# A change to a kernel

A Trainium2 kernel in raw Bass. Each change is traced through the code before it is run; then its result is given, and at the end why.

## The kernel

This version passes the check below. Parts that the changes do not touch are left out, as marked.

~~~python
from contextlib import ExitStack
import concourse.bass as bass
from concourse import mybir
F32 = mybir.dt.float32
BF16 = mybir.dt.bfloat16
AX = mybir.AxisListType
ALU = mybir.AluOpType
ACT = mybir.ActivationFunctionType
P = 128
def macaron_program(nc: bass.Bass, a, out):
    NB, L, D = a["u"].shape
    KT = D // P
    NT = NB * L // P
    NC = L // P
    DI, CW = a["out_proj"].shape[0], a["conv_w"].shape[1]
    NH = a["D"].shape[0]
    HD = DI // NH
    CD = a["conv_w"].shape[0]
    CT = CD // P
    XT = DI // P
    H = a["d1_w"].shape[1]
    HT = H // P
    STEPS = 4
# ... lines 24 to 27 left out
    with ExitStack() as ctx:
        def sb(name, shape, dt=F32):
            return ctx.enter_context(nc.sbuf_tensor(name, shape, dt))
        def sem(name):
# ... lines 32 to 36 left out
        bank = [x[:, :] for x in banks]
        x_sb = [sb(f"x{n}", [P, NT, D]) for n in range(3)]
        x_sb.append(x_sb[0])
        xn = sb("xn", [P, NT, D])
        xnT = sb("xnT", [P, KT, NT * P])
        ident = sb("ident", [P, P])
        ones = sb("ones", [P, P])
        avg = sb("avg", [P, P])
# ... lines 45 to 50 stand in the diff
        w_gate = sb("w_gate", [P, KT, D])
        w_agg = sb("w_agg", [P, KT, D])
        w_bc = sb("w_bc", [P, KT, D])
        w_d1 = sb("w_d1", [P, 3, KT, H], BF16)
        w_d2 = sb("w_d2", [P, 3, HT, D], BF16)
        conv_w = sb("conv_w", [P, CT, CW])
        row_gate_b = sb("row_gate_b", [1, D])
        gam = sb("gam", [P, D])
# ... lines 59 to 65 stand in the diff
            n_rows += n
        rows = sb("rows", [n_rows, P])
        cols = sb("cols", [P, n_rows])
        def col(name):
            at, n = row_at[name]
            return cols[:, at:at + n]
        OTHERS = [i for i in range(NT) if i not in LAST]
        PAIR = [[2 * g, 2 * g + 1] for g in range(PAIRS)]
        LN = [("in", LAST, EPS_LN), ("last", LAST, EPS_FFN), ("in", OTHERS, EPS_LN)]
# ... lines 75 to 79 left out
        for p, i in enumerate(ORDER):
            IN2[p] = len(LN)
            LN.append(("in", [i], EPS_LN))
            if i in LAST:
                LAST2[p] = len(LN)
                LN.append(("last", [i], EPS_FFN))
# ... lines 86 to 95 left out
        xnn = sb("xnn", [P, NB, D])
        sz = sb("sz", [P, NT, DI])
        sg, o = sz[:, :, 0:D], sz[:, :, D:2 * D]
        lastT = sb("lastT", [P, KT, NB])
        lastg = sb("lastg", [P, KT, NB])
        th = sb("th", [P, 2 * (STEPS + 1), KT, NB])
        thb = sb("thb", [P, 2 * STEPS, KT, NB])
        tg = sb("tg", [P, KT, NB])
        tr = sb("tr", [P, KT, NB])
# ... lines 105 to 111 stand in the diff
        gW = sb("gW", [P, HT])
        mgW = sb("mgW", [P, HT, NB])
# ... lines 114 to 124 stand in the diff
        rs = sb("rs", [P, NB])
        hr = sb("hr", [P, HT, NB])
        hb = sb("hb", [P, HT, NB])
        hg = sb("hg", [P, HT, NB])
        c1 = sb("c1", [P, HT])
        cv = sb("cv", [P, 3, L])
# ... lines 131 to 137 stand in the diff
        def part(q, c):
            w = (w_d1, w_d2)[q // 2][:, c, :, :].rearrange("p t n -> p (t n)")
            n = KT * H // 2
            return w[:, q % 2 * n:(q % 2 + 1) * n]
        N64 = NT * NH
        dtv = sb("dtv", [P, NT, NH])
# ... lines 144 to 155 left out
        R = sb("R", [P, 2, NH, P])
        E = sb("E", [P, 2, NH, P])
        M = E
# ... lines 159 to 165 left out
        S_first = x_sb[0][:, :, :].rearrange("p t n -> p (t n)").rearrange("p (s n) -> p s n", n=DI)
# ... lines 167 to 171 left out
        sr = sb("sr", [P, NT])
        ld_x, ld_x2, ld_rows, ld_agg, ld_gate, ld_bc, ld_aff, ld_head, ld_in, ld_conv, ld_out = map(
            sem, "ld_x ld_x2 ld_rows ld_agg ld_gate ld_bc ld_aff ld_head ld_in ld_conv ld_out".split())
        ld_d = [sem(n) for n in ("ld_d1_first", "ld_d1_second", "ld_d2_first", "ld_d2_second")]
        consts_zeroed, consts_done, rows_T, cols_ready, gamma_ready, beta_ready, out_scaled = map(
            sem, "consts_zeroed consts_done rows_T cols_ready gamma_ready beta_ready out_scaled".split())
        bn_done, ag_done, ve_done, rstd_done, nb_done, xn_last, xn_others, xn_mamba, xn2_done, xnn_done = map(
            sem, "bn_done ag_done ve_done rstd_done nb_done xn_last xn_others xn_mamba xn2_done xnn_done".split())
# ... lines 180 to 193 stand in the diff
        proj_ps, tap0_done, conv_done, xc_done, z_ps, sz_done = map(
            sem, "proj_ps tap0_done conv_done xc_done z_ps sz_done".split())
        R_done, seg_ready, E_done, M_done, G_ps, GT_done, Bt_ps, Bt_done = map(
            sem, "R_done seg_ready E_done M_done G_ps GT_done Bt_ps Bt_done".split())
        xt_ps, xt_done, xdt_done, xw_done, xD_done, st_ps, Sd_done, S_done = map(
            sem, "xt_ps xt_done xdt_done xw_done xD_done st_ps Sd_done S_done".split())
        y_ps, yoff_ps, yo_done, yd_done, xo_done, u_done, ss_done, se_done, sr_done = map(
            sem, "y_ps yoff_ps yo_done yd_done xo_done u_done ss_done se_done sr_done".split())
        uT_ps, uT_done, out_ps, x2_done, stored = map(
            sem, "uT_ps uT_done out_ps x2_done stored".split())
# ... lines 204 to 206 left out
        def as_row(v):
            return v.rearrange("(o n) -> o n", o=1)
        def every_partition(v):
            return as_row(v).to_broadcast([P, v.shape[0]])
        def all_of(n):
            return 16 * n
        STATES = [i for i in range(NT) if i % NC < NC - 1]
        Z_WITH = {1 + n: n for n in range(NT - 2)}
        TURN_WITH = {CT + 1 + i: i for i in range(NC)}
        z_bank = lambda n: 7 if n in (1, 3, 5) else 6
        STATE_WITH = {CT + 2 + n: n for n in range(NC - 1)}
# ... lines 218 to 221 left out
        def offs(p):
            return sum(i % NC > 0 for i in ORDER[:p])
        THOUGHT_AT = NB + 1
        STEP_AT = {THOUGHT_AT + 1 + s: s for s in range(STEPS)}
        @block.sync
        def _(sp):
            for i in LAST:
                sp.dma_start(x_sb[0][:, i, :], x_tiles[:, i, :]).then_inc(ld_x, 16)
            for t in range(KT):
                sp.dma_start(raw[t], a["d1_w"][t * P:(t + 1) * P, :]).then_inc(ld_d[t], 16)
            for name, n in ROWS[0::2]:
                at, _ = row_at[name]
                sp.dma_start(rows[at:at + n, :], a[name].rearrange("(t p) -> t p", p=P)).then_inc(ld_rows, 16)
            sp.dma_start(w_agg[:, :, :], a["agg_w"].rearrange("(t p) n -> p t n", p=P)).then_inc(ld_agg, 16)
            for b in range(NB):
                sp.dma_start(x_sb[0][:, NC * b:LAST[b], :], x_tiles[:, NC * b:LAST[b], :]).then_inc(ld_x2, 16)
            for h in range(2):
                rows_of = a["d2_w"][h * H // 2:(h + 1) * H // 2, :]
                sp.dma_start(raw[2 + h].rearrange("p (t n) -> p t n", n=D), rows_of.rearrange("(t p) n -> p t n", p=P)).then_inc(ld_d[2 + h], 16)
            sp.dma_start(row_gate_b[:, :], as_row(a["gate_b"])).then_inc(ld_gate, 16)
            sp.dma_start(gam[:, :], every_partition(a["out_gamma"])).then_inc(ld_aff, 16)
            sp.dma_start(bet[:, :], every_partition(a["out_beta"])).then_inc(ld_aff, 16)
            for n, name in enumerate(("dt_bias", "A_log", "D")):
# ... lines 245 to 250 stand in the diff
            for p, i in enumerate(ORDER):
                sp.wait_ge(x_done, NT + p + 1)
                sp.dma_start(out_tiles[:, i, :], x_sb[3][:, i, :]).then_inc(stored, 16)
# ... lines 254 to 262 stand in the diff
                               pattern=[[1, P]], channel_multiplier=-1).then_inc(consts_done, 1)
            pool.affine_select(out=after[:, :], in_=after[:, :], compare_op=ALU.is_gt, fill=0.0, base=0,
                               pattern=[[-1, P]], channel_multiplier=1).then_inc(consts_done, 1)
            def inv_root(dst, src, n):
                return pool.tensor_tensor(dst, src, mhalf[:, 0:1].to_broadcast([P, n]), ALU.pow)
# ... lines 268 to 271 left out
            def thought_rstd(n):
                pool.wait_ge(vs_done, n + 1)
                inv_root(rs[:, :], vs[:, :], NB).then_inc(rs_done, 1)
            def add_beta(x, part):
                pool.wait_ge(beta_ready, 1)
# ... lines 277 to 284 stand in the diff
                thought_rstd(s)
                if s == 0:
                    ln_rstd(2)
                if s == 2:
                    pool.wait_ge(xn_others, len(OTHERS))
                    for g in range(PAIRS):
                        add_beta(x_sb[0], slice(2 * g, 2 * g + 2))
            def add_xn(g):
                pair = slice(2 * g, 2 * g + 2)
                pool.wait_ge(ob_done, 2 * g + 2)
                pool.tensor_tensor(o[:, pair, :], o[:, pair, :], xn[:, pair, :], ALU.add).then_inc(o_done, 1)
# ... lines 296 to 307 left out
            def seg_moving(p):
                if p >= 2:
                    pool.wait_ge(seg_ready, p - 1)
                pool.tensor_tensor(R[:, p % 2, :, :], dA[:, ORDER[p], :].unsqueeze(2).to_broadcast([P, NH, P]),
                                   tri[:, :].unsqueeze(1).to_broadcast([P, NH, P]), ALU.mult).then_inc(R_done, 1)
            def per_head(dst, src, w):
                return pool.tensor_tensor(dst.rearrange("p (h q) -> p h q", h=NH), src.rearrange("p (h q) -> p h q", h=NH),
                                          w.unsqueeze(2).to_broadcast([P, NH, HD]), ALU.mult)
# ... lines 316 to 329 left out
            for t in range(XT):
                pool.tensor_scalar(w_out[:, t, :], w_out[:, t, :], col("norm_w")[:, t:t + 1], None, ALU.mult).then_inc(out_scaled, 1)
# ... lines 332 to 342 left out
            for p in range(NT):
# ... lines 344 to 347 left out
                if p in STEP_AT:
                    thought_rstd(STEPS + STEP_AT[p])
                if ORDER[p] % NC > 0:
                    pool.wait_ge(yo_done, offs(p) + 1)
                    pool.wait_ge(xD_done, p + 1)
                    pool.tensor_tensor(xD[:, p % 2, :], xD[:, p % 2, :], yo[:, p % 2, :], ALU.add).then_inc(xo_done, 1)
# ... lines 354 to 360 left out
                inv_root(sr[:, ORDER[p]:ORDER[p] + 1], se[:, ORDER[p]:ORDER[p] + 1], 1).then_inc(sr_done, 1)
                if p >= 2:
                    pool.wait_ge(xn2_done, p - 1)
                    add_beta(x_sb[2], slice(ORDER[p - 2], ORDER[p - 2] + 1))
            ln_rstd(IN2[NT - 1])
            def last_beta(p):
                pool.wait_ge(xn2_done, p + 1)
                add_beta(x_sb[2], slice(ORDER[p], ORDER[p] + 1))
# ... lines 369 to 384 left out
        def _(act):
            for name, n in ROWS[1::2]:
                at, _ = row_at[name]
# ... lines 388 to 393 left out
            def gate(i):
                act.wait_ge(gate_ps, i + 1)
                act.activation(sg[:, i, :], bank[(2, 3, 6, 7)[i % 4]][:, 0:D], ACT.Tanh, scale=0.5).then_inc(sg_done, 1)
# ... lines 397 to 413 left out
            def normalise_pair(g):
                at = bn_before[MAMBA[g]]
# ... lines 416 to 517 left out
        def _(pe):
            pe.wait_ge(consts_done, 3)
            pe.wait_ge(ld_rows, all_of(len(ROWS)))
            pe.transpose(bank[5][:, 0:n_rows], rows[:, :], ident[0:n_rows, 0:n_rows]).then_inc(rows_T, 1)
            def turn(r, g):
# ... lines 523 to 530 left out
                for i in PAIR[g]:
                    for t in range(KT):
                        last = pe.transpose(bank[n % 2][:, t * 2 * P + (i % 2) * P:t * 2 * P + (i % 2 + 1) * P],
                                            xn[:, i, t * P:(t + 1) * P], ident[:, :])
                last.then_inc(xnT_ps, 1)
            def gate(i):
                if i == 0:
                    pe.wait_ge(ld_gate, all_of(2))
                if i >= 4:
                    pe.wait_ge(sg_done, i - 3)
                pe.wait_ge(xnT_done, i // 2 + 1)
                dst = bank[(2, 3, 6, 7)[i % 4]][:, 0:D]
                for t in range(KT):
                    pe.matmul(dst, xnT[:, t, i * P:(i + 1) * P], w_gate[:, t, :], start=(t == 0), stop=False)
                pe.matmul(dst, ones[0:1, :], row_gate_b[:, :], start=False, stop=True).then_inc(gate_ps, 1)
            def thought_in(f):
                pe.wait_ge(xnn_done, NB * (f + 1))
                pe.wait_ge(cols_ready, 1)
                for b in range(NB):
                    for t in range(KT):
                        last = pe.matmul(bank[5][:, t * NB + b:t * NB + b + 1], xnn[:, b, t * P:(t + 1) * P], ident[:, P - 1:P],
                                         start=True, stop=True)
                last.then_inc(last_ps, 1)
            def thought_agg(f):
                pe.wait_ge(ld_agg, 16)
                pe.wait_ge(last_done, f + 1)
                for m in range(KT):
                    for t in range(KT):
                        last = pe.matmul(bank[5][:, 4 + m * NB:4 + (m + 1) * NB], w_agg[:, t, m * P:(m + 1) * P], lastg[:, t, :],
                                         start=(t == 0), stop=(t == KT - 1))
                last.then_inc(agg_ps, 1)
            def variance(n):
                pe.wait_ge(sq_done, n + 1)
                for t in range(KT):
                    last = pe.matmul(bank[5][:, 8:8 + NB], avg[:, :], sq[:, t, :], start=(t == 0), stop=(t == KT - 1))
                last.then_inc(var_ps, 1)
            def up(f, s):
                n, at = STEPS * f + s, (STEPS + 1) * f + s
                pe.wait_ge(th_done, at + 1)
                for t in range(KT):
                    last = pe.matmul(bank[5][:, 8:8 + NB], avg[:, :], th[:, at, t, :], start=(t == 0), stop=(t == KT - 1))
                last.then_inc(mean_ps, 1)
# ... lines 573 to 577 left out
                for m in range(HT):
                    if f == 0 and m == HT // 2:
                        variance(n)
                    for c in range(3):
                        for t in range(KT):
                            moving = tp[:, t, :, 0:(TC if n == 0 else NB)]
                            last = pe.matmul(bank[4][:, m * 3 * TC:m * 3 * TC + width], w_d1[:, c, t, m * P:(m + 1) * P], moving,
                                             start=(c == 0 and t == 0), stop=(c == 2 and t == KT - 1))
                last.then_inc(h_ps, 1)
            def down(f, s):
                n = STEPS * f + s
                pe.wait_ge(h_lo, n + 1)
                if n == 0:
                    pe.wait_ge(w_lo, 4)
                for m in range(KT):
                    for c in range(3):
                        for t in range(HT):
                            last = pe.matmul(bank[5][:, 16 + m * 3 * NB:16 + (m + 1) * 3 * NB], w_d2[:, c, t, m * P:(m + 1) * P],
# ... lines 596 to 617 stand in the diff
            for s in range(STEPS):
                up(0, s)
                if s >= 2:
# ... lines 621 to 631 stand in the diff
            pe.wait_ge(ld_in, 16)
            def dt_products():
                base = DI + CD
                pe.wait_ge(xnT_done, 2 * PAIRS)
                for i in range(NT):
                    for t in range(KT):
                        last = pe.matmul(bank[5][:, i * NH:(i + 1) * NH], xnT[:, t, i * P:(i + 1) * P], w_in[:, t, base:base + NH],
                                         start=(t == 0), stop=(t == KT - 1))
                last.then_inc(dt_ps, 1)
            def project(n):
                b, ct = divmod(n, CT)
# ... lines 643 to 648 left out
                for t in range(KT):
                    last = pe.matmul(bank[(2, 3, 4)[n % 3]], w_in[:, t, DI + ct * P:DI + (ct + 1) * P], xnT[:, t, b * L:(b + 1) * L],
                                     start=(t == 0), stop=(t == KT - 1))
                last.then_inc(proj_ps, 1)
            def gate_z(n):
                if n in (6, 7):
                    pe.wait_ge(sz_done, n)
                elif n >= 2:
                    pe.wait_ge(sz_done, n - 1)
                i = Z_ORDER[n]
                for t in range(KT):
                    last = pe.matmul(bank[z_bank(n)], xnT[:, t, i * P:(i + 1) * P], w_in[:, t, 0:DI],
                                     start=(t == 0), stop=(t == KT - 1))
                last.then_inc(z_ps, 1)
            def sums():
                pe.wait_ge(dA_done, 1)
                moving = dA[:, :, :].rearrange("p t h -> p (t h)")
                pe.matmul(bank[5][:, 0:N64], tri[:, :], moving, start=True, stop=True)
                pe.matmul(bank[5][:, N64:2 * N64], ones[:, :], moving, start=True, stop=True).then_inc(cs_ps, 1)
            def turn_x(i):
                pe.wait_ge(xc_done, CT * (i // NC + 1) - 1)
                if i >= 2:
                    pe.wait_ge(xt_done, i - 1)
                for t in range(XT):
                    last = pe.transpose(bank[i % 2][:, t * P:(t + 1) * P], xc[:, t, i * P:(i + 1) * P], ident[:, :])
                last.then_inc(xt_ps, 1)
                if i in STATES:
# ... lines 676 to 680 left out
                    pe.transpose(bank[5][:, 0:P], xc[:, XT, i * P:(i + 1) * P], ident[:, :]).then_inc(Bt_ps, 1)
# ... lines 682 to 689 left out
            for n in range(NB * CT):
# ... lines 691 to 709 left out
            def segments(p):
# ... lines 711 to 713 left out
                for j in range(2):
                    last = pe.matmul(bank[2 + j], after[:, :], R[:, p % 2, :, :].rearrange("p h l -> p (h l)")[:, j * 512:(j + 1) * 512],
                                     start=True, stop=True)
                last.then_inc(seg_ready, 1)
            def b_by_c(p):
                tok = slice(ORDER[p] * P, (ORDER[p] + 1) * P)
                if p == 0:
# ... lines 721 to 728 stand in the diff
            def from_state(p):
                i = ORDER[p]
                if i % NC > 0:
                    pe.wait_ge(S_done, STATES.index(i - 1) + 1)
                    if offs(p) >= 1:
# ... lines 734 to 739 stand in the diff
                pe.wait_ge(xdt_done, p + 1)
                if p >= 1:
                    pe.wait_ge(yd_done, p)
                else:
                    pe.wait_ge(sz_done, NT)
                for h in range(NH):
                    last = pe.matmul(bank[6][:, h * HD:(h + 1) * HD], M[:, p % 2, h, :], xdt[:, p % 2, h * HD:(h + 1) * HD],
                                     start=True, stop=True)
                last.then_inc(y_ps, 1)
            def turn_u(p):
                pe.wait_ge(u_done, p + 1)
                if p >= 2:
                    pe.wait_ge(xnT2_done, p - 1)
                elif p == 1:
                    pe.wait_ge(uT_done, 1)
                for t in range(XT):
                    last = pe.transpose(bank[0][:, t * P:(t + 1) * P], yd[:, p % 2, t * P:(t + 1) * P], ident[:, :])
                last.then_inc(uT_ps, 1)
# ... lines 758 to 769 stand in the diff
                i = ORDER[p]
                pe.wait_ge(xn2_done, p + 1)
                pe.wait_ge(uT_done, min(p + 2, NT))
                for t in range(KT):
                    last = pe.transpose(bank[0][:, t * P:(t + 1) * P], xn[:, i, t * P:(t + 1) * P], ident[:, :])
                last.then_inc(xnT2_ps, 1)
# ... lines 776 to 783 stand in the diff
                    pe.matmul(bank[1][:, 0:D], xnT[:, t, tok], w_gate[:, t, :], start=(t == 0), stop=False)
                pe.matmul(bank[1][:, 0:D], ones[0:1, :], row_gate_b[:, :], start=False, stop=True).then_inc(gate2_ps, 1)
            segments(0)
            b_by_c(0)
            for p in range(NT):
# ... lines 789 to 793 left out
                if p in STEP_AT:
                    up(1, STEP_AT[p])
# ... lines 796 to 799 left out
                    thought_agg(1)
                if p in STEP_AT:
                    variance(STEPS + STEP_AT[p])
                within_chunk(p)
                if p >= 2:
# ... lines 805 to 820 stand in the diff
        def _(dve):
            def ln_stats(k, src, wait):
                tiles = LN_TILES[k]
                at = bn_before[k]
                for n, i in enumerate(tiles):
                    wait(i)
                    dve.bn_stats(bn[:, at + n, :], src(n, i)).then_inc(bn_done, 1)
                for n, i in enumerate(tiles):
                    dve.wait_ge(bn_done, at + n + 1)
                    dve.bn_aggr(mv[:, at + n, :], bn[:, at + n, :]).then_inc(ag_done, 1)
                dve.wait_ge(ag_done, bn_before[k + 1])
                dve.tensor_scalar(ve[:, at:bn_before[k + 1]], mv[:, at:bn_before[k + 1], 1], LN_EPS[k], None, ALU.add).then_inc(ve_done, 1)
            def normalise(k, n, src, dst):
                at = bn_before[k] + n
                return dve.tensor_scalar(dst, src, mv[:, at, 0:1], rstd[:, at:at + 1], ALU.subtract, ALU.mult)
# ... lines 836 to 839 left out
            wide = lambda v: v.unsqueeze(2).to_broadcast([P, v.shape[1], NB])
            def without_high(q):
                dve.wait_ge(w_hi, q + 1)
                dve.tensor_tensor(raw[q], raw[q], part(q, 0), ALU.subtract).then_inc(w_left, 1)
            def low(q):
                dve.wait_ge(w_mid, q + 1)
                dve.tensor_tensor(part(q, 2), raw[q], part(q, 1), ALU.subtract).then_inc(w_lo, 1)
            def columns():
# ... lines 848 to 850 left out
                at, _ = row_at["pn_gamma"]
                both = cols[:, at:at + 2 * KT].rearrange("p (c t) -> p t c", c=2)
                dve.tensor_copy(tp[:, :, 0, NB:TC], both).then_inc(gb_parts, 1)
                dve.wait_ge(gb_parts, 1)
                dve.tensor_tensor(gb_rest[:, :, :], both, tp[:, :, 0, NB:TC], ALU.subtract).then_inc(gb_parts, 1)
# ... lines 856 to 858 left out
                dve.tensor_tensor(tp[:, :, 2, NB:TC], gb_rest[:, :, :], tp[:, :, 1, NB:TC], ALU.subtract).then_inc(gb_parts, 2)
            def thought_start(f):
                dve.wait_ge(last_ps, f + 1)
                dve.tensor_tensor(lastT[:, :, :], bank[5][:, 0:KT * NB].rearrange("p (t b) -> p t b", t=KT), wide(col("in_gamma")),
                                  ALU.mult).then_inc(last_mid, 1)
                dve.wait_ge(last_mid, f + 1)
                dve.tensor_tensor(lastg[:, :, :], lastT[:, :, :], wide(col("in_beta")), ALU.add).then_inc(last_done, 1)
            def thought_first(f):
                dve.wait_ge(agg_ps, f + 1)
                at = (STEPS + 1) * f
                dve.tensor_tensor(th[:, at, :, :], bank[5][:, 4:4 + KT * NB].rearrange("p (t b) -> p t b", t=KT), wide(col("agg_b")),
                                  ALU.add).then_inc(th_done, 1)
            def step_parts(f, s):
                n, at = STEPS * f + s, (STEPS + 1) * f + s
                now = th[:, at, :, :]
                dve.wait_ge(th_done, at + 1)
                dve.tensor_tensor(tg[:, :, :], now, wide(col("pn_gamma")), ALU.mult).then_inc(tg_done, 1)
# ... lines 876 to 880 left out
                dve.tensor_tensor(tr[:, :, :], tg[:, :, :], tp[:, :, 0, 0:NB], ALU.subtract).then_inc(t_left, 1)
# ... lines 882 to 884 left out
                dve.tensor_tensor(tp[:, :, 2, 0:NB], tr[:, :, :], tp[:, :, 1, 0:NB], ALU.subtract).then_inc(t_lo, 1)
            def step_mean(f, s):
                n, at = STEPS * f + s, (STEPS + 1) * f + s
                now = th[:, at, :, :]
# ... lines 889 to 891 left out
                dve.tensor_tensor(dc[:, :, :], now, mu[:, :].unsqueeze(1).to_broadcast([P, KT, NB]), ALU.subtract).then_inc(dc_done, 1)
                dve.wait_ge(dc_done, n + 1)
                dve.tensor_tensor(sq[:, :, :], dc[:, :, :], dc[:, :, :], ALU.mult).then_inc(sq_done, 1)
                dve.tensor_tensor(thb[:, n, :, :], now, wide(col("d2_b")), ALU.add).then_inc(thb_done, 1)
                by_mean = mu[:, :].unsqueeze(1).to_broadcast([P, HT, NB])
                if n > 0:
                    dve.tensor_tensor(mgW[:, :, :], wide(gW[:, :]), by_mean, ALU.mult).then_inc(mgW_done, 1)
            def step_variance(n):
                dve.wait_ge(var_ps, n + 1)
                dve.tensor_scalar(vs[:, :], bank[5][:, 8:8 + NB], EPS_FFN, None, ALU.add).then_inc(vs_done, 1)
            def step_hidden(n):
                by_mean = mu[:, :].unsqueeze(1).to_broadcast([P, HT, NB])
                dve.wait_ge(h_ps, n + 1)
                hidden = bank[4][:, 0:HT * 3 * TC].rearrange("p (m r) -> p m r", m=HT)
                if n == 0:
                    both = hidden[:, :, :].rearrange("p m (c j) -> p m j c", c=3)
                    dve.tensor_reduce(gW[:, :], both[:, :, NB, :], AX.X, ALU.add).then_inc(gW_done, 1)
                    dve.tensor_reduce(c1[:, :], both[:, :, NB + 1, :], AX.X, ALU.add).then_inc(c1_done, 1)
                    dve.wait_ge(gW_done, 1)
                    dve.tensor_tensor(mgW[:, :, :], wide(gW[:, :]), by_mean, ALU.mult).then_inc(mgW_done, 1)
                    dve.wait_ge(c1_done, 1)
                    dve.tensor_tensor(c1[:, :], c1[:, :], col("d1_b"), ALU.add).then_inc(c1_done, 1)
# ... lines 914 to 916 left out
                dve.tensor_reduce(hs[:, :, :], here, AX.X, ALU.add).then_inc(hs_done, 1)
                dve.wait_ge(hs_done, n + 1)
                dve.wait_ge(mgW_done, n + 1)
                dve.tensor_tensor(hc[:, :, :], hs[:, :, :], mgW[:, :, :], ALU.subtract).then_inc(hc_done, 1)
                dve.wait_ge(hc_done, n + 1)
                dve.wait_ge(rs_done, n + 1)
                dve.tensor_tensor(hr[:, :, :], hc[:, :, :], rs[:, :].unsqueeze(1).to_broadcast([P, HT, NB]), ALU.mult).then_inc(hr_done, 1)
                dve.wait_ge(hr_done, n + 1)
                dve.wait_ge(c1_done, 2)
                dve.tensor_tensor(hb[:, :, :], hr[:, :, :], wide(c1[:, :]), ALU.add).then_inc(hb_done, 1)
            def step_gelu(n):
                dve.wait_ge(gelu_done, n + 1)
                if n >= 1:
                    dve.wait_ge(d2_ps, n)
                dve.tensor_copy(hp[:, :, 0, :], hg[:, :, :]).then_inc(h_hi, 1)
                dve.wait_ge(h_hi, n + 1)
                dve.tensor_tensor(hrest[:, :, :], hg[:, :, :], hp[:, :, 0, :], ALU.subtract).then_inc(h_left, 1)
# ... lines 934 to 936 left out
                dve.tensor_tensor(hp[:, :, 2, :], hrest[:, :, :], hp[:, :, 1, :], ALU.subtract).then_inc(h_lo, 1)
            def step_end(f, s):
                n, at = STEPS * f + s, (STEPS + 1) * f + s
                dve.wait_ge(d2_ps, n + 1)
                dve.tensor_reduce(dsum[:, :, :], bank[5][:, 16:16 + KT * 3 * NB].rearrange("p (t c b) -> p t b c", t=KT, c=3),
                                  AX.X, ALU.add).then_inc(dsum_done, 1)
# ... lines 943 to 969 stand in the diff
                                         op0=ALU.add, op1=ALU.mult).then_inc(ob_done, 1)
            def out_centred(k):
                for n, i in enumerate(LN_TILES[k]):
                    dve.scalar_tensor_tensor(out=o[:, i, :], in0=o[:, i, :], scalar=mv[:, bn_before[k] + n, 0:1], in1=gam[:, :],
                                             op0=ALU.subtract, op1=ALU.mult).then_inc(og_done, 1)
            def out_added(f, before, k):
                dve.wait_ge(rstd_done, k + 1)
                for n, i in enumerate(LN_TILES[k]):
                    dve.wait_ge(og_done, NT * f + before + n + 1)
                    dve.wait_ge(xb_done, before // 2 + 1 if f == 0 else PAIRS + before + n + 1)
                    at = bn_before[k] + n
                    dve.scalar_tensor_tensor(out=x_sb[2 * f + 1][:, i, :], in0=o[:, i, :], scalar=rstd[:, at:at + 1],
                                             in1=x_sb[2 * f][:, i, :], op0=ALU.mult, op1=ALU.add).then_inc(x_done, 1)
            tiles_of = lambda t: lambda n, i: t[:, i, :]
            x = x_sb[0]
            ln_stats(0, tiles_of(x), lambda i: dve.wait_ge(ld_x, all_of(NB)))
# ... lines 986 to 997 left out
            for s in range(STEPS):
# ... lines 999 to 1005 left out
                if s == 1:
                    dve.wait_ge(ld_aff, all_of(2))
                    dve.tensor_scalar(bet[:, :], bet[:, :], 0.5, None, ALU.mult).then_inc(beta_ready, 1)
                    dve.tensor_scalar(gam[:, :], gam[:, :], 0.5, None, ALU.mult).then_inc(gamma_ready, 1)
                step_hidden(s)
                if s == 0:
                    low(2)
                step_gelu(s)
                if s == 0:
                    low(3)
                    ln_stats(2, tiles_of(x), lambda i: dve.wait_ge(ld_x2, all_of(NB)))
# ... lines 1017 to 1024 stand in the diff
                    dve.wait_ge(sg_done, i + 1)
                    gated(i)
            def out_stats(g):
                ln_stats(OUT1[g], tiles_of(o), lambda i: dve.wait_ge(o_done, g + 1))
            def out_pair(g):
                out_added(0, 2 * g, OUT1[g])
                ln_stats(MAMBA[g], tiles_of(x_sb[1]), lambda i: dve.wait_ge(x_done, i + 1))
            def mamba_bias(g):
                at = bn_before[MAMBA[g]]
                dve.wait_ge(rstd_done, MAMBA[g] + 1)
                dve.scalar_tensor_tensor(out=nb[:, 2 * g:2 * g + 2], in0=mv[:, at:at + 2, 0], scalar=-1.0, in1=rstd[:, at:at + 2],
                                         op0=ALU.mult, op1=ALU.mult).then_inc(nb_done, 1)
# ... lines 1037 to 1057 left out
            by_tile = lambda v: v.unsqueeze(1).to_broadcast([P, NT, NH])
            flat = lambda v: v[:, :, :].rearrange("p t h -> p (t h)")
            def dt_start():
                dve.wait_ge(ld_head, all_of(3))
                dve.wait_ge(dt_ps, 1)
                dve.tensor_tensor(dtv[:, :, :], bank[5][:, 0:N64].rearrange("p (t h) -> p t h", t=NT), by_tile(head_par[:, 0, :]),
                                  ALU.add).then_inc(dt_v, 1)
                dve.wait_ge(dt_v, 1)
                dve.scalar_tensor_tensor(out=flat(dtn), in0=flat(dtv), scalar=-1.0, in1=flat(dtv), op0=ALU.mult, op1=ALU.min).then_inc(dt_n, 1)
            def dt_end():
                dve.wait_ge(dt_l, 1)
                dve.scalar_tensor_tensor(out=flat(dt), in0=flat(dtv), scalar=0.0, in1=flat(dtl), op0=ALU.max, op1=ALU.add).then_inc(dt_done, 1)
                dve.wait_ge(dt_done, 1)
                dve.wait_ge(ea_done, 1)
                dve.scalar_tensor_tensor(out=dA[:, :, :], in0=dt[:, :, :], scalar=-1.0, in1=by_tile(ea[:, :]), op0=ALU.mult,
                                         op1=ALU.mult).then_inc(dA_done, 1)
            heads = lambda v: v.rearrange("p (h q) -> p h q", h=NH)
            def convolve(n):
                b, ct = divmod(n, CT)
                dve.wait_ge(tap0_done, n + 1)
                for k in range(1, CW):
# ... lines 1079 to 1081 left out
                    dve.scalar_tensor_tensor(out=dst, in0=bank[(2, 3, 4)[n % 3]][:, 0:L - k], scalar=conv_w[:, ct, CW - 1 - k:CW - k],
                                             in1=dst, op0=ALU.mult, op1=ALU.add).then_inc(conv_done, 1)
            def sums():
# ... lines 1085 to 1087 left out
                dve.tensor_tensor(flat(rest), bank[5][:, N64:2 * N64], flat(cs), ALU.subtract).then_inc(rest_done, 2)
# ... lines 1089 to 1095 left out
            def advance(n):
                i = STATES[n]
                if i % NC > 0:
                    dve.wait_ge(S_done, n)
                    dve.tensor_tensor(heads(Sd[:, n % 2, :]), heads(state(i - 1)), dec[:, i, :].unsqueeze(2).to_broadcast([P, NH, HD]),
                                      ALU.mult).then_inc(Sd_done, 1)
# ... lines 1102 to 1104 left out
                else:
                    dve.wait_ge(Sd_done, n - i // NC)
                    dve.tensor_tensor(state(i), Sd[:, n % 2, :], bank[7], ALU.add).then_inc(S_done, 1)
            for n in range(NB * CT):
# ... lines 1109 to 1115 left out
                if n == CT:
                    dve.wait_ge(exps_done, 2)
                    dve.tensor_tensor(flat(wd), flat(erest), flat(dt), ALU.mult).then_inc(wd_done, 1)
# ... lines 1119 to 1127 left out
            def masked(p):
# ... lines 1129 to 1131 left out
                dve.tensor_tensor(GT[:, p % 2, :], bank[1][:, 0:P], tri[:, :], ALU.mult).then_inc(GT_done, 1)
            def weights(p):
                dve.wait_ge(E_done, p + 1)
                dve.wait_ge(GT_done, p + 1)
                dve.tensor_tensor(M[:, p % 2, :, :], E[:, p % 2, :, :], GT[:, p % 2, :].unsqueeze(1).to_broadcast([P, NH, P]), ALU.mult)\
                   .then_inc(M_done, 1)
            def residual(p):
# ... lines 1139 to 1145 stand in the diff
                i = ORDER[p]
                normalise_group(IN2[p], x_sb[2], xn2_done)
                if p in LAST2:
                    ln_stats(LAST2[p], tiles_of(xn), lambda i: dve.wait_ge(xn2_done, p + 1))
                    dve.wait_ge(rstd_done, LAST2[p] + 1)
                    normalise(LAST2[p], 0, xn[:, i, :], xnn[:, p, :]).then_inc(xnn_done, 1)
            def gated_2(g):
                for p in (2 * g, 2 * g + 1):
                    dve.wait_ge(sg2_done, p + 1)
# ... lines 1155 to 1159 left out
            for p in range(NT):
                i, j = ORDER[p], p % 2
                step = STEP_AT.get(p)
# ... lines 1163 to 1172 left out
                if i % NC > 0:
                    dve.wait_ge(yoff_ps, offs(p) + 1)
                    if offs(p) == 0:
                        dve.wait_ge(S_done, len(STATES))
                    elif offs(p) >= 2:
                        dve.wait_ge(xo_done, offs(p) - 1)
                    dve.tensor_tensor(heads(yo[:, j, :]), heads(bank[7]), ecs[:, i, :].unsqueeze(2).to_broadcast([P, NH, HD]), ALU.mult)\
                       .then_inc(yo_done, 1)
                if step is not None:
                    step_variance(STEPS + step)
# ... lines 1183 to 1186 left out
                if step is not None:
                    step_hidden(STEPS + step)
                dve.wait_ge(y_ps, p + 1)
                if i % NC > 0:
                    dve.wait_ge(xo_done, offs(p) + 1)
# ... lines 1192 to 1196 left out
                dve.tensor_tensor(yd[:, j, :], bank[6], xD[:, j, :], ALU.add).then_inc(yd_done, 1)
                if step is not None:
                    step_gelu(STEPS + step)
                dve.wait_ge(yd_done, p + 1)
                dve.wait_ge(sz_done, Z_ORDER.index(i) + 1)
                dve.tensor_tensor(yd[:, j, :], yd[:, j, :], sz[:, i, :], ALU.mult).then_inc(u_done, 1)
                if p >= 1:
                    residual(p - 1)
                if p == NB:
                    next_xn(p - 1)
                dve.wait_ge(ss_done, p + 1)
# ... lines 1208 to 1216 stand in the diff
            gated_2(0)
            gated_2(1)
            out_stats_2(0)
            gated_2(2)
            out_centred(OUT2)
            out_stats_2(1)
# ... lines 1223 to 1232 left out
_SHORT = {
    "u": "L0_attn_u", "in_proj": "L0_attn_in_proj_kernel", "conv_w": "L0_attn_conv1d_weight", "conv_b": "L0_attn_conv1d_bias",
    "dt_bias": "L0_attn_dt_bias", "A_log": "L0_attn_A_log", "D": "L0_attn_D", "norm_w": "L0_attn_norm_weight",
    "out_proj": "L0_attn_out_proj_kernel", "in_gamma": "L0_ffn_in_gamma", "in_beta": "L0_ffn_in_beta", "agg_w": "L0_ffn_agg_w",
    "agg_b": "L0_ffn_agg_b", "pn_gamma": "L0_ffn_pn_gamma", "pn_beta": "L0_ffn_pn_beta", "d1_w": "L0_ffn_d1_w",
    "d1_b": "L0_ffn_d1_b", "d2_w": "L0_ffn_d2_w", "d2_b": "L0_ffn_d2_b", "bc_w": "L0_ffn_bc_w", "bc_b": "L0_ffn_bc_b",
# ... lines 1239 to 1256 left out
~~~

## The check

Each version is built for the chip and then run in the instruction-level simulator with its race detector on. The run must end, and the outputs must be finite and agree with the reference within bounds. A version can fail by a data race, a semaphore race, a deadlock, NaN or inf, wrong values, a read of memory that it has not written, or a refusal by the build. The simulator fills memory that was never written with NaN and refuses most reads of bytes that still belong to an earlier tile.

## Change 1, to the kernel above

~~~diff
--- before.py
+++ after.py
@@ -45,6 +45,7 @@
         tri = sb("tri", [P, P])
         after = sb("after", [P, P])
         mhalf = sb("mhalf", [P, 1])
+        half_row = sb("half_row", [1, P])
         zero = sb("zero", [P, 1])
         w_in = sb("w_in", [P, KT, a["in_proj"].shape[1]])
         w_out = sb("w_out", [P, XT, D])
@@ -59,7 +60,7 @@
         bet = sb("bet", [P, D])
         head_par = sb("head_par", [P, 3, NH])
         ROWS = [("in_gamma", KT), ("in_beta", KT), ("agg_b", KT), ("pn_gamma", KT), ("pn_beta", KT),
-                ("d2_b", KT), ("d1_b", HT), ("norm_w", XT), ("conv_b", CT), ("bc_b", KT)]
+                ("d2_b", KT), ("d1_b", HT), ("norm_w", XT), ("conv_b", CT)]
         row_at, n_rows = {}, 0
         for name, n in ROWS:
             row_at[name] = (n_rows, n)
@@ -105,7 +106,6 @@
         TC = NB + 2
         tp = sb("tp", [P, KT, 3, TC], BF16)
         gb_rest = sb("gb_rest", [P, KT, 2])
-        gb_mid = sb("gb_mid", [P, KT, 2])
         hp = sb("hp", [P, HT, 3, NB], BF16)
         hrest = sb("hrest", [P, HT, NB])
         mu = sb("mu", [P, NB])
@@ -114,11 +114,8 @@
         hs = sb("hs", [P, HT, NB])
         hc = sb("hc", [P, HT, NB])
         dsum = sb("dsum", [P, KT, NB])
-        bcol = sb("bcol", [P, KT, NB])
-        brest = sb("brest", [P, KT, NB])
-        bp = sb("bp", [P, 3, KT, NB], BF16)
-        identb = sb("identb", [P, P], BF16)
-        onesb = sb("onesb", [P, P], BF16)
+        row_bc_b = sb("row_bc_b", [1, D])
+        th_rep = sb("th_rep", [P, KT, NB, P])
         dc = sb("dc", [P, KT, NB])
         sq = sb("sq", [P, KT, NB])
         vs = sb("vs", [P, NB])
@@ -131,7 +128,6 @@
         flat_cv = cv[:, :, :].rearrange("p t n -> p (t n)")
         uT = flat_cv[:, 0:2 * DI].rearrange("p (s t n) -> p s t n", s=2, n=P)
         usq = flat_cv[:, 2 * DI:3 * DI]
-        bdiag = sb("bdiag", [P, 3, KT * NB, P], BF16)
         xc = sb("xc", [P, CT, NB * L])
         flat_xc = xc[:, :, :].rearrange("p t n -> p (t n)")
         raw = [flat_xc[:, q * KT * H // 2:(q + 1) * KT * H // 2] for q in range(4)]
@@ -180,14 +176,14 @@
         xnT_ps, xnT_done, gate_ps, sg_done = map(sem, "xnT_ps xnT_done gate_ps sg_done".split())
         xnT2_ps, xnT2_done, gate2_ps, sg2_done = map(sem, "xnT2_ps xnT2_done gate2_ps sg2_done".split())
         w_hi, w_left, w_mid, w_lo, gb_parts, gb_left = map(sem, "w_hi w_left w_mid w_lo gb_parts gb_left".split())
-        last_ps, last_mid, last_done, agg_ps, th_done, consts16 = map(
-            sem, "last_ps last_mid last_done agg_ps th_done consts16".split())
+        last_ps, last_mid, last_done, agg_ps, th_done = map(
+            sem, "last_ps last_mid last_done agg_ps th_done".split())
         tg_done, t_hi, t_left, t_mid, t_lo, mean_ps, mu_done, dc_done, sq_done, var_ps, vs_done, rs_done = map(
             sem, "tg_done t_hi t_left t_mid t_lo mean_ps mu_done dc_done sq_done var_ps vs_done rs_done".split())
         gW_done, c1_done, mgW_done, h_ps, hs_done, hc_done, hr_done, hb_done, gelu_done, h_hi, h_left, h_mid, h_lo = map(
             sem, "gW_done c1_done mgW_done h_ps hs_done hc_done hr_done hb_done gelu_done h_hi h_left h_mid h_lo".split())
-        d2_ps, thb_done, dsum_done, bcol_ps, bcol_done, b_hi, b_left, b_mid, b_lo, bdiag_done, bc_ps = map(
-            sem, "d2_ps thb_done dsum_done bcol_ps bcol_done b_hi b_left b_mid b_lo bdiag_done bc_ps".split())
+        d2_ps, thb_done, dsum_done, rep_done, bc_ps = map(
+            sem, "d2_ps thb_done dsum_done rep_done bc_ps".split())
         ob_done, o_done, og_done, xb_done, x_done = map(sem, "ob_done o_done og_done xb_done x_done".split())
         dt_ps, dt_v, dt_n, dt_e, dt_l, dt_done, ea_done, dA_done, cs_ps, cs_done, rest_done, exps_done, wd_done = map(
             sem, "dt_ps dt_v dt_n dt_e dt_l dt_done ea_done dA_done cs_ps cs_done rest_done exps_done wd_done".split())
@@ -245,6 +241,7 @@
                 sp.dma_start(head_par[:, n, :], every_partition(a[name])).then_inc(ld_head, 16)
             sp.dma_start(conv_w[:, :, :], a["conv_w"].rearrange("(t p) k -> p t k", p=P)).then_inc(ld_conv, 16)
             sp.dma_start(w_gate[:, :, :], a["gate_w"].rearrange("(t p) n -> p t n", p=P)).then_inc(ld_gate, 16)
+            sp.dma_start(row_bc_b[:, :], as_row(a["bc_b"])).then_inc(ld_bc, 16)
             sp.dma_start(w_bc[:, :, :], a["bc_w"].rearrange("(t p) n -> p t n", p=P)).then_inc(ld_bc, 16)
             sp.dma_start(w_in[:, :, :], a["in_proj"].rearrange("(t p) n -> p t n", p=P)).then_inc(ld_in, 16)
             sp.dma_start(w_out[:, :, :], a["out_proj"].rearrange("(t p) n -> p t n", p=P)).then_inc(ld_out, 16)
@@ -254,9 +251,9 @@
             sp.wait_ge(stored, all_of(NT))
         @block.gpsimd
         def _(pool):
-            for t, v in ((ident, 0.0), (ones, 1.0), (avg, 1.0 / D), (tri, 1.0), (after, 1.0), (mhalf, -0.5), (zero, 0.0)):
+            for t, v in ((ident, 0.0), (ones, 1.0), (avg, 1.0 / D), (tri, 1.0), (after, 1.0), (mhalf, -0.5), (zero, 0.0), (half_row, 0.5)):
                 pool.memset(t[:, :], v).then_inc(consts_zeroed, 1)
-            pool.wait_ge(consts_zeroed, 7)
+            pool.wait_ge(consts_zeroed, 8)
             pool.affine_select(out=ident[:, :], in_=ident[:, :], compare_op=ALU.not_equal, fill=1.0, base=0,
                                pattern=[[-1, P]], channel_multiplier=1).then_inc(consts_done, 1)
             pool.affine_select(out=tri[:, :], in_=tri[:, :], compare_op=ALU.is_ge, fill=0.0, base=0,
@@ -277,8 +274,6 @@
                 pool.tensor_tensor(x[:, part, :], x[:, part, :],
                                    bet[:, :].unsqueeze(1).to_broadcast([P, part.stop - part.start, D]), ALU.add).then_inc(xb_done, 1)
             pool.wait_ge(consts_done, 3)
-            pool.tensor_copy(identb[:, :], ident[:, :]).then_inc(consts16, 1)
-            pool.tensor_copy(onesb[:, :], ones[:, :]).then_inc(consts16, 1)
             ln_rstd(0)
             ln_rstd(1)
             for s in range(STEPS):
@@ -596,22 +591,13 @@
                                              hp[:, t, :, :].rearrange("p c b -> p (c b)"),
                                              start=(c == 0 and t == 0), stop=(c == 2 and t == HT - 1))
                 last.then_inc(d2_ps, 1)
-            def spread_columns(f):
-                pe.wait_ge(ld_bc, 16)
-                at = (STEPS + 1) * f + STEPS
-                pe.wait_ge(th_done, at + 1)
-                for m in range(KT):
-                    for t in range(KT):
-                        last = pe.matmul(bank[5][:, 4 + m * NB:4 + (m + 1) * NB], w_bc[:, t, m * P:(m + 1) * P], th[:, at, t, :],
-                                         start=(t == 0), stop=(t == KT - 1))
-                last.then_inc(bcol_ps, 1)
-            def spread_rows(f):
-                pe.wait_ge(bdiag_done, 3 * (f + 1))
+            def spread(f):
+                pe.wait_ge(ld_bc, all_of(2))
+                pe.wait_ge(rep_done, f + 1)
                 for b in range(NB):
                     for t in range(KT):
-                        for c in range(3):
-                            last = pe.matmul(bank[4][:, b * D + t * P:b * D + (t + 1) * P], onesb[:, :], bdiag[:, c, t * NB + b, :],
-                                             start=(c == 0), stop=(c == 2))
+                        pe.matmul(bank[4][:, b * D:(b + 1) * D], th_rep[:, t, b, :], w_bc[:, t, :], start=(t == 0), stop=False)
+                    last = pe.matmul(bank[4][:, b * D:(b + 1) * D], half_row[:, :], row_bc_b[:, :], start=False, stop=True)
                 last.then_inc(bc_ps, 1)
             thought_in(0)
             thought_agg(0)
@@ -621,11 +607,8 @@
                     turn(0, 2 * s - 4)
                     turn(0, 2 * s - 3)
                 down(0, s)
-            spread_columns(0)
-            gate(0)
-            gate(1)
-            spread_rows(0)
-            for i in range(2, NT):
+            spread(0)
+            for i in range(NT):
                 gate(i)
             turn(1, 0)
             turn(1, 1)
@@ -721,8 +704,6 @@
                     pe.wait_ge(xt_done, NT)
                 elif p >= 4:
                     pe.wait_ge(sg2_done, p - 3)
-                elif p == 3:
-                    pe.wait_ge(x2_done, 1)
                 else:
                     pe.wait_ge(GT_done, p)
                 pe.matmul(bank[1][:, 0:P], xc[:, XT, tok], xc[:, XT + 1, tok], start=True, stop=True).then_inc(G_ps, 1)
@@ -734,6 +715,8 @@
                         pe.wait_ge(yo_done, offs(p))
                     else:
                         pe.wait_ge(S_done, len(STATES))
+                    if p >= 2:
+                        pe.wait_ge(x2_done, p - 1)
                     pe.matmul(bank[7], xc[:, XT + 1, i * P:(i + 1) * P], state(i - 1), start=True, stop=True).then_inc(yoff_ps, 1)
             def within_chunk(p):
                 pe.wait_ge(M_done, p + 1)
@@ -758,12 +741,11 @@
             def project_out(p):
                 pe.wait_ge(uT_done, p + 1)
                 pe.wait_ge(out_scaled, XT)
-                if p + 2 < NT:
-                    pe.wait_ge(GT_done, p + 3)
-                else:
-                    pe.wait_ge(sg2_done, p - 1)
+                pe.wait_ge(yo_done, offs(min(p + 2, NT)))
+                if p >= 1:
+                    pe.wait_ge(x2_done, p)
                 for t in range(XT):
-                    last = pe.matmul(bank[1][:, 0:D], uT[:, p % 2, t, :], w_out[:, t, :],
+                    last = pe.matmul(bank[7][:, 0:D], uT[:, p % 2, t, :], w_out[:, t, :],
                                      start=(t == 0), stop=(t == XT - 1))
                 last.then_inc(out_ps, 1)
             def turn_xn2(p):
@@ -776,8 +758,8 @@
             def gate2(p):
                 tok = slice(ORDER[p] * P, (ORDER[p] + 1) * P)
                 pe.wait_ge(xnT2_done, p + 1)
-                if p + 1 < NT:
-                    pe.wait_ge(x2_done, p + 2)
+                if p + 3 < NT:
+                    pe.wait_ge(GT_done, p + 4)
                 else:
                     pe.wait_ge(sg2_done, p)
                 for t in range(KT):
@@ -805,16 +787,15 @@
                     turn_xn2(p - 2)
                 if p >= 1:
                     project_out(p - 1)
+                if p in STEP_AT:
+                    down(1, STEP_AT[p])
                 if p >= 2:
                     gate2(p - 2)
-                if p in STEP_AT:
-                    down(1, STEP_AT[p])
-            spread_columns(1)
             turn_u(NT - 1)
             project_out(NT - 1)
             turn_xn2(NT - 2)
+            spread(1)
             gate2(NT - 2)
-            spread_rows(1)
             turn_xn2(NT - 1)
             gate2(NT - 1)
         @block.vector
@@ -943,27 +924,11 @@
                 dve.wait_ge(dsum_done, n + 1)
                 dve.wait_ge(thb_done, n + 1)
                 dve.tensor_tensor(th[:, at + 1, :, :], dsum[:, :, :], thb[:, n, :, :], ALU.add).then_inc(th_done, 1)
-            def vector_parts(f):
-                dve.wait_ge(bcol_ps, f + 1)
-                dve.tensor_tensor(bcol[:, :, :], bank[5][:, 4:4 + KT * NB].rearrange("p (t b) -> p t b", t=KT), wide(col("bc_b")),
-                                  ALU.add).then_inc(bcol_done, 1)
-                dve.wait_ge(bcol_done, 2 * f + 1)
-                dve.tensor_scalar(bcol[:, :, :], bcol[:, :, :], 0.5, None, ALU.mult).then_inc(bcol_done, 1)
-                dve.wait_ge(bcol_done, 2 * f + 2)
-                dve.tensor_copy(bp[:, 0, :, :], bcol[:, :, :]).then_inc(b_hi, 1)
-                dve.wait_ge(b_hi, f + 1)
-                dve.tensor_tensor(brest[:, :, :], bcol[:, :, :], bp[:, 0, :, :], ALU.subtract).then_inc(b_left, 1)
-                dve.wait_ge(b_left, f + 1)
-                dve.tensor_copy(bp[:, 1, :, :], brest[:, :, :]).then_inc(b_mid, 1)
-                dve.wait_ge(b_mid, f + 1)
-                dve.tensor_tensor(bp[:, 2, :, :], brest[:, :, :], bp[:, 1, :, :], ALU.subtract).then_inc(b_lo, 1)
-            def vector_diagonals(f):
-                dve.wait_ge(b_lo, f + 1)
-                dve.wait_ge(consts16, 2)
-                for c in range(3):
-                    dve.tensor_tensor(bdiag[:, c, :, :], identb[:, :].unsqueeze(1).to_broadcast([P, KT * NB, P]),
-                                      bp[:, c, :, :].rearrange("p t b -> p (t b)").unsqueeze(2).to_broadcast([P, KT * NB, P]),
-                                      ALU.mult).then_inc(bdiag_done, 1)
+            def repeat_thought(f):
+                at = (STEPS + 1) * f + STEPS
+                dve.wait_ge(th_done, at + 1)
+                dve.tensor_scalar(th_rep[:, :, :, :], th[:, at, :, :].unsqueeze(3).to_broadcast([P, KT, NB, P]), 0.5, None,
+                                  ALU.mult).then_inc(rep_done, 1)
             def gated(i):
                 b = i // NC
                 dve.scalar_tensor_tensor(out=o[:, i, :], in0=sg[:, i, :], scalar=1.0, in1=bank[4][:, b * D:(b + 1) * D],
@@ -1017,8 +982,7 @@
                 if s == 1:
                     normalise_group(2, x, xn_others)
                 step_end(0, s)
-            vector_parts(0)
-            vector_diagonals(0)
+            repeat_thought(0)
             dve.wait_ge(bc_ps, 1)
             def gated_pair(g):
                 for i in PAIR[g]:
@@ -1139,7 +1103,7 @@
                 i = ORDER[p]
                 dve.wait_ge(out_ps, p + 1)
                 dve.wait_ge(sr_done, p + 1)
-                dve.scalar_tensor_tensor(out=x_sb[2][:, i, :], in0=bank[1][:, 0:D], scalar=sr[:, i:i + 1],
+                dve.scalar_tensor_tensor(out=x_sb[2][:, i, :], in0=bank[7][:, 0:D], scalar=sr[:, i:i + 1],
                                          in1=x_sb[1][:, i, :], op0=ALU.mult, op1=ALU.add).then_inc(x2_done, 1)
                 ln_stats(IN2[p], tiles_of(x_sb[2]), lambda i: dve.wait_ge(x2_done, p + 1))
             def next_xn(p):
@@ -1208,9 +1172,8 @@
                 dve.tensor_scalar(se[:, i:i + 1], ss[:, i:i + 1], 1.0 / DI, EPS_LN, ALU.mult, ALU.add).then_inc(se_done, 1)
                 if step is not None:
                     step_end(1, step)
+            repeat_thought(1)
             next_xn(NT - 2)
-            vector_parts(1)
-            vector_diagonals(1)
             residual(NT - 1)
             next_xn(NT - 1)
             dve.wait_ge(bc_ps, 2)
~~~

### Trace

1. The hunks in order.
 - `half_row` [1,P] added.
 - `("bc_b", KT)` leaves `ROWS`.
 - `gb_mid`, `bcol`, `brest`, `bp`, `identb`, `onesb`, `bdiag` go; `row_bc_b` [1,D] and `th_rep` [P,KT,NB,P] come.
 - Semaphores `consts16`, `bcol_*`, `b_*`, `bdiag_done` go; `rep_done` comes.
 - SP loads `row_bc_b` on `ld_bc`.
 - Pool has 8 memsets and waits `consts_zeroed` 8; the two bf16 copies go.
 - PE: `spread` replaces two functions, writing bank 4.
 - `b_by_c` loses its p == 3 branch; `from_state` gains an `x2_done` wait.
 - `project_out` moves from bank 1 to bank 7; `gate2` waits differently; `down(1,..)` moves ahead of `gate2`; the tail is reordered.
 - DVE: `repeat_thought` replaces the split into parts; `residual` reads bank 7.

2. Sizes. `bank[1][:, 0:D]`, whole-bank DI and L, and `j * 512` over NH*P give DI = 512, NH = 8. The row `b * D` in one bank with NB = 2, KT = 2 gives D = 256; L = 512, NC = 4, NT = 8 fit the printed indices. Per partition the new tiles take 512 + 1024 + 2048 = 3584 bytes. The removed ones take 16 + 16 + 16 + 24 + 256 + 256 + 3072 = 3656, so the footprint does not grow.

3. Rows. `bc_b` was the last entry, so the other `row_at` offsets hold. SP now loads 5 rows entries and the `ROWS[1::2]` loop 4; PE waits `all_of(len(ROWS))` = 9*16, which matches. Every printed `col("bc_b")` is removed.

4. Who writes `half_row` before PE reads it? The memset is the eighth; pool waits 8 before the affine selects, and PE waits `consts_done` 3 at its start. The memset is ordered through pool's wait. Any unseen wait of 7 would still cover the first seven, since `half_row` is last. `row_bc_b` and `w_bc` each add 16 to `ld_bc`, and `spread` waits 32, the full sum; the Trainium skill's DMA page says only the full count means landed. Closed.

5. `spread` operands. Stationary `th_rep[:, t, b, :]` is [128,128], moving `w_bc[:, t, :]` is [128,256], output [128,256] at column b*256 of bank 4: two regions fill 512 columns. Each output row is the sum of 0.5*th*w over t, and the K = 1 product adds 0.5*bc_b. The old code also halved vector plus bias, so values agree. Does the second `start=True` clear the first group's bits? Yes, per the Trainium skill's PSUM page, but b = 0 is already stopped and data stays. No loss.

6. `repeat_thought`: at = 4 waits `th_done` 5; at = 9 waits 10. Each f gives one `thought_first` and four `step_end` increments, so 5 and 10 match. The input [P,2,2,1] is broadcast to [P,2,2,128], equal to the output, three free dims as in the printed reduces. Does f = 1 overwrite `th_rep` while `spread(0)` reads? DVE waits `bc_ps` 1 after `repeat_thought(0)`. Closed.

7. Bank 4 before each `spread`: `rep_done` follows `th_done`, which follows the hidden reduce of the last step on DVE. For f = 0 the readers are the gated ops after `bc_ps` 1, for f = 1 those after `bc_ps` 2. Bank 5 loses the column product; `dt_products` still follows `spread(0)`, thus the last `dsum` read. Clean.

8. Bank 7 in the PE loop. Trip p has `project_out(p - 1)`, which waits `yo_done` offs(p+1) and, for p >= 2, `x2_done` p-1. ORDER begins with the LAST tiles (`xnn[:, p, :]`), so trip 1: offs(2) = 2, both yoff products read. `from_state` call lines are left out; the printed tail of the loop holds none, so it is issued before `project_out`, and the wait offs(p+1) fits `from_state(p)` in trip p.
 - Trip 3: `from_state(3)` waits `x2_done` 2, so residual(1) has read bank 7.
 - Trip 5: `project_out(4)` waits `x2_done` 4, residual(3), while the latest writer is `project_out(3)` of trip 4.
 - A tile with i % NC == 0 skips `from_state`, but `project_out(p)` itself waits `x2_done` p.
 - Tail: `project_out(7)` waits offs(8) and `x2_done` 7.
 Earlier state products: `from_state(0)` waits `S_done` for all states. Every writer/reader pair in bank 7 is ordered.

9. Does that make a cycle? DVE in trip p does yo(p), then yd, u, then `residual(p-1)`. PE in trip p needs yo(p) and `x2_done` p-1, the latter from DVE trip p-1, whose `residual(p-2)` needed nothing on PE later than `project_out(p-2)` of PE trip p-1. No cycle.

10. Bank 1. Trip p issues `b_by_c(p+1)` (the removed `GT_done` p+3 wait fits this), then `gate2(p-2)`.
 - `b_by_c(3)` in trip 2: no `gate2` or `project_out` has used bank 1 yet; `GT_done` 3 covers G(2). The lost branch guarded the moved product.
 - `gate2(0)`, trip 2: waits `GT_done` 4, covering G(3).
 - `b_by_c(4)`: waits `sg2_done` 1.
 - `gate2(4)`, trip 6: `GT_done` 8.
 - `gate2(5)`: 8 < 8 is false, `sg2_done` 5; then 6 and 7.
 Each prior reader is covered.

11. `down` ahead of `gate2`. Could ACT run the gate's tanh before the GELU that `down` needs? ACT's order is left out, but the old `gate2(p-2)` waited `x2_done` p, i.e. `residual(p-1)`, which on DVE follows `step_gelu` in the same trip. The GELU therefore already had to precede that tanh. `down` waits `h_lo`, which needs `within_chunk(p)` and earlier products only. `step_end` still gets its `d2_ps`. Closed.

12. Does dropping the `x2_done` wait expose `sg` (part of `sz`) to ACT's write during the DVE multiply? `gate2(p)` waits `xnT2_done`, whose transpose waits `xn2_done` p+1, after `u_done` of the same tile on DVE. Indices of the ACT write are unprinted; by tile it is safe.

13. Tail. DVE: `repeat_thought(1)`, `next_xn(6)`, `residual(7)`, `next_xn(7)`. PE: `turn_u(7)`, `project_out(7)`, `turn_xn2(6)`, `spread(1)`, `gate2(6)`, `turn_xn2(7)`, `gate2(7)`. `turn_xn2(6)` needs `next_xn(6)`, which comes before DVE waits for anything later on PE; `spread(1)` needs `rep_done` 2, already issued. `residual(7)` needs `out_ps` 8, issued before. In the first half, `gate(0)` and `gate(1)` now follow `spread(0)`, which waits on loads and DVE only.

14. Leftover names: `gb_mid` could be used only in unprinted lines; the printed subtract reads `tp[:, :, 1, ...]`, so nothing shown needs it. The riskiest access is `project_out` writing bank 7 between yoff products; `pe.wait_ge(yo_done, offs(min(p + 2, NT)))` with the `x2_done` waits closes it. The forecast is a pass.

Verdict before the run: it passes the check (chance of passing: 84 in 100).

### Result

The version passed the check.

## Why change 1 passed

A near version failed with a data race:

~~~text
PsumBankConflict: PSUM bank conflict (core 0): PE WRITE(bank7) and the earlier DVE READ(bank7) both use PSUM bank 7, partitions 0-31, and nothing orders them: the earlier instruction is DVE instruction #435 and engine PE is only synchronized with DVE instructions through #434.
[cut]
~~~

From that version to this one:

~~~diff
--- before.py
+++ after.py
@@ -743,4 +743,6 @@
                 pe.wait_ge(out_scaled, XT)
                 pe.wait_ge(yo_done, offs(min(p + 2, NT)))
+                if p >= 1:
+                    pe.wait_ge(x2_done, p)
                 for t in range(XT):
                     last = pe.matmul(bank[7][:, 0:D], uT[:, p % 2, t, :], w_out[:, t, :],
~~~

The easiest place to break is the new PSUM home of the output product: `project_out` now writes `bank[7][:, 0:D]` and `residual` reads it on DVE, while `from_state` also uses bank 7. PE must wait until the previous tile has been read out. The line that keeps this is `pe.wait_ge(x2_done, p)` under `if p >= 1:`.

The near version lacks only that wait, and the checker names a PE write of bank 7 against an earlier DVE read, #435, with PE ordered through #434. In the DVE loop the `u_done` multiply is directly followed by the read in `residual(p - 1)`, which fits those two ids.

The likely pair is `project_out(NT - 1)` against `residual(6)`; the message does not name it. Inside the loop `turn_xn2(p - 2)` precedes `project_out(p - 1)` and its `xn2_done` wait already covers the read in `residual(p - 2)`. In the tail `project_out(NT - 1)` precedes `turn_xn2(NT - 2)`; The latest DVE instruction that PE has then waited for is the multiply behind `turn_u`'s `u_done` wait.

The rule is in the message and in the Trainium skill's PSUM page: accesses by two engines to one bank and quadrant must be ordered.

The trace in hindsight. The forecast was right. Step 8 decided it: its tail line, "`project_out(7)` waits offs(8) and `x2_done` 7", names the wait that the near version lacks. Step 14 puts the risk "between yoff products"; the likely failing pair comes after the last of them, yet the `x2_done` waits it cites close that pair too. Recounts hold: 3584 and 3656 bytes, 9 rows entries, `th_done` 5 and 10, `GT_done` 8 for `gate2(4)`. Steps 8, 10, 11 and 12 lean on left-out lines for call sites and ACT's order; step 2 infers its shapes, and step 4 speculates about an unseen wait. The pass settles the doubts about bank order and cycles in the simulator only; a chip run is not run.

To carry over. When a product moves to another PSUM bank, check for each write that the engine has waited on the previous reader there, and check the calls after the loop separately, since a wait that covers loop trips may come later in the tail.
